# A change to a kernel

A Trainium2 kernel in raw Bass. Each change is traced through the code before it is run; then its result is given, and at the end why.

## The inputs

The reference program's inputs, by name, type and shape:

~~~text
x: float32 [8, 512, 256]
ctx_1024: float32 [8, 512, 256]
mask_1x1xSxS2_bk0: bool [1, 1, 512, 512]
L0_attn_Wq_down: float32 [256, 1024]
L0_attn_Wk_down: float32 [256, 1024]
L0_attn_Wv_down: float32 [256, 1024]
L0_attn_Wq_up_c: float32 [64, 8]
L0_attn_Wq_up_e: float32 [64, 8]
L0_attn_Wk_up_c: float32 [64, 8]
L0_attn_Wk_up_e: float32 [64, 8]
L0_attn_Wv_up: float32 [64, 16]
L0_attn_Wc: float32 [256, 256]
L0_xattn_w_q: float32 [256, 256]
L0_xattn_b_q: float32 [256]
L0_xattn_w_k: float32 [256, 256]
L0_xattn_b_k: float32 [256]
L0_xattn_w_v: float32 [256, 256]
L0_xattn_b_v: float32 [256]
L0_xattn_w_o: float32 [256, 256]
L0_xattn_b_o: float32 [256]
L0_ffn_router_w: float32 [256, 8]
L0_ffn_router_b: float32 [8]
L0_ffn_w1: float32 [8, 256, 1024]
L0_ffn_b1: float32 [8, 1024]
L0_ffn_w2: float32 [8, 1024, 256]
L0_ffn_b2: float32 [8, 256]
~~~

## The kernel

This version passes the check below. Parts that the changes do not touch are left out, as marked.

~~~python
import concourse.bass as bass
from concourse import mybir
from contextlib import ExitStack
F32 = mybir.dt.float32
F32R = mybir.dt.float32r
BF16 = mybir.dt.bfloat16
I32 = mybir.dt.int32
U8 = mybir.dt.uint8
ALU = mybir.AluOpType
ACT = mybir.ActivationFunctionType
AX = mybir.AxisListType
P = 128
B, S, C = 8, 512, 256
H, DH = 16, 16
LAT = 64
TT = S // P
KT = C // P
GROUPS, GH = 4, 4
PAIRS = H // 2
TURNS = 2 * B
NG = TURNS * GROUPS
SPAN = 16 * GROUPS
KEY_ROW = 3
SHIFT_ROW = 63
P1_ROWS = 63
ST_ROWS = 64
VW = DH + 1
VROW = H * VW + 16
BIG = float(2 ** 30)
EPS = 1e-5
E_N, DFF, CAP = 8, 1024, 512
NT = B * TT
NTOK = B * S
ROW = C + E_N
AHEAD = 13
ORDER = {"pv": 0, "st": 1, "p1": 2}
M_KINDS = ("xt", "qk", "v", "mt", "og", "ot", "y", "xt3", "lg", "bo")
def is_cross(t):
    return t >= B
def turned_by_vector(s):
    return s[0] == "qk" and s[1] == 0 and s[3] == 1
def pooled(s):
    return s[0] == "qk" and (not is_cross(s[1]) or s[2] == 0) and not turned_by_vector(s)
def high_first(s):
    return s[0] in ("xt", "ot") or (s[0] == "qk" and is_cross(s[1]) and s[2] == 1) or by_scalar(s)
def by_scalar(s):
    return s[0] == "xt3" or (s[0] in ("qk", "v") and is_cross(s[1]) and (s[0] == "v" or s[2] == 0))
def second_reader(s):
    return high_first(s) and not by_scalar(s)
def program():
    at = {}
    def put(u, *step):
        at.setdefault(u, []).append(step)
# ... lines 54 to 70 left out
        far, near, own, after = (SPAN * (t + i) for i in (-2, -1, 0, 1))
# ... lines 72 to 116 left out
def ordinals(steps, of):
    place = {}
    for s in steps:
        if of(s):
            place[s] = len(place)
    return place
STEPS = program()
M = ordinals(STEPS, lambda s: s[0] in M_KINDS)
BY_M = sorted(M, key=M.get)
HI = ordinals(STEPS, high_first)
FREED = ordinals([s[1:] if s[0] == "rest" else s for s in STEPS if not (s[0] in M_KINDS and second_reader(s))],
                 lambda s: s[0] in M_KINDS and not by_scalar(s))
PO = ordinals(STEPS, pooled)
def attention(nc, x_in, x1, x_out, table, dram, ident, identb, logits):
    ctx = ExitStack()
    with ctx:
        def sb(n, shape, dt):
            return ctx.enter_context(nc.sbuf_tensor(n, shape, dt))
        def sem(n):
            return ctx.enter_context(nc.semaphore(n))
# ... lines 137 to 194 left out
        ps_p1 = ctx.enter_context(nc.psum_tensor("ps_p1", [P, 3, S], F32))
        ps_st = ctx.enter_context(nc.psum_tensor("ps_st", [P, 2, S], F32))
        ps_o = ctx.enter_context(nc.psum_tensor("ps_o", [P, S], F32))
        ps_m = ctx.enter_context(nc.psum_tensor("ps_m", [P, 2, S], F32))
# ... lines 199 to 251 left out
        STACK_DMAS = 12
        MASK_LINKS = 9
        x_v = [a.rearrange("(b t p) c -> b p t c", b=B, p=P) for a in (x_in, x1, x_out, table)]
        key_dram = nc.dram_tensor("key_mask", [1, S], F32).ap()
        def width(g, kt):
            return 0 if is_cross(g // GROUPS) else kt * P
        def keys_of(g, qt):
            return S if is_cross(g // GROUPS) else (qt + 1) * P
        def p1_tile(n):
            return n % 2, n // 2 % TT, n // 8
        def evicted(engine, s):
            if by_scalar(s):
                engine.wait_ge(h_done, HI[s] + 1)
            else:
                engine.wait_ge(m_free, FREED[s] + 1)
        def rope_of(s):
            return rope2 if PO[s] in (1, 3, 5) else rope
        def m_bank(s):
            return ps_m[:, M[s] % 2, :]
        turned = [ps_st[:, 0, :], ps_st[:, 1, :], ps_o[:, :]]
        def head_order(w):
            return w.rearrange("p (r d j) -> p r d j", r=2, d=DH)
        def head_from(bank):
            return bank.rearrange("p (j r d) -> p r d j", r=2, d=DH)
        block = ctx.enter_context(nc.Block())
        @block.sync
        def _(sp):
            def xload(t):
                if t > 0:
                    sp.wait_ge(xn_ready, t)
                if is_cross(t):
                    sp.wait_ge(stored, 16 * (t - B + 1))
                sp.dma_start(xin[:, :, :], x_v[t // B][t % B]).then_inc(x_loaded, 16)
# ... lines 285 to 301 left out
            for s in STEPS:
# ... lines 303 to 373 left out
                elif kind == "key":
# ... lines 375 to 377 left out
                    for r in range(2):
                        row = 64 * r + KEY_ROW
                        sp.dma_start(kst[row:row + 1, buf, :, :].bitcast(F32),
                                     key_dram.unsqueeze(1).to_broadcast([1, PAIRS, S])).then_inc(key_row, 16)
            sp.wait_ge(stored, 16 * TURNS)
            sp.wait_ge(rows_stored, 16 * B)
        @block.gpsimd
        def _(pool):
# ... lines 386 to 394 left out
            def link(ins):
                chain[0] += 1
                ins.then_inc(pool_chain, 1)
                pool.wait_ge(pool_chain, chain[0])
            def deviation(i):
                v, y, a = (lnw[:, i, k, :] for k in range(3))
                link(nc.gpsimd.tensor_scalar(out=v, in0=mv[:, i, :, 1], scalar1=1.0, scalar2=EPS, op0=ALU.mult, op1=ALU.add))
                link(nc.gpsimd.tensor_tensor(out=y, in0=v, in1=half_neg[:, :], op=ALU.pow))
                link(nc.gpsimd.tensor_tensor(out=a, in0=y, in1=y, op=ALU.mult))
                link(nc.gpsimd.tensor_tensor(out=a, in0=a, in1=v, op=ALU.mult))
                link(nc.gpsimd.tensor_scalar(out=a, in0=a, scalar1=-0.5, scalar2=1.5, op0=ALU.mult, op1=ALU.add))
                link(nc.gpsimd.tensor_tensor(out=y, in0=y, in1=a, op=ALU.mult))
            def normalize(x, i, done):
                for t in range(TT):
                    last = nc.gpsimd.tensor_scalar(out=xn[:, t, :], in0=x[:, t, :], scalar1=mv[:, i, t, 0:1],
                                                   scalar2=lnw[:, i, 1, t:t + 1], op0=ALU.subtract, op1=ALU.mult)
                last.then_inc(done, 1)
            def split(hi, lo, src, done):
                link(nc.gpsimd.tensor_scalar(out=hi, in0=src, scalar1=1.0, scalar2=0.0, op0=ALU.mult, op1=ALU.add))
                nc.gpsimd.tensor_tensor(out=lo, in0=src, in1=hi.bitcast(F32), op=ALU.subtract).then_inc(done, 1)
            def run(steps):
                for s in steps:
# ... lines 417 to 441 left out
                    elif kind == "rotate" and pooled(("qk",) + s[1:]):
                        s = ("qk",) + s[1:]
                        t, side, r = s[1:]
                        if is_cross(t):
                            pool.wait_ge(h_done, HI[s] + 1)
                            link(nc.gpsimd.tensor_tensor(out=rope[:, r, :], in0=rope[:, r, :], in1=some_key[:, :], op=ALU.mult))
                        else:
# ... lines 449 to 501 left out
            def fold(i):
                pe.wait_ge(down_loaded[i], 16)
                for half in range(2):
                    for j in range(4):
                        pair = 4 * half + j
                        last = nc.tensor.matmul(ps_p1[32 * j:32 * j + 32, i, half * C:(half + 1) * C], up[:, i, :],
                                                down[i][:, pair * C:(pair + 1) * C], start=True, stop=True)
                last.then_inc(prep_mm, 1)
            def turn_weights(i):
                pe.wait_ge(prep_raw, i + 1)
                for ct in range(KT):
                    for half in range(2):
                        at = ct * C + half * P
                        last = nc.tensor.transpose(turned[i][:, at:at + P], folded[i][:, half * C + ct * P:half * C + ct * P + P], ident[:, :])
                last.then_inc(prep_turned, 1)
            def three(out, w, wsl, x_h, x_l, xsl, x_first):
                n = 0
                for kt in range(KT):
                    for wp, xp in ((0, x_h), (0, x_l), (1, x_h)):
                        a, c = w(wp, kt)[:, wsl], xp[:, kt, xsl]
                        last = nc.tensor.matmul(out, c if x_first else a, a if x_first else c,
                                                start=(n == 0), stop=(n == 3 * KT - 1))
                        n += 1
                return last
            def keep_busy(bank, n):
                for _ in range(n):
                    nc.tensor.matmul(bank, identb[:, :], lower_t[:, 0, :], start=True, stop=True)
# ... lines 529 to 705 left out
        @block.scalar
        def _(act):
            def clear(buf):
                for rows, value, done in ((kst, zero, kst_zero), (qst, unit, qst_ones)):
                    for half in range(2):
                        nc.scalar.activation(rows[:, buf, 4 * half:4 * half + 4, :], value[:, :].unsqueeze(2).to_broadcast([P, 4, S]),
                                             ACT.Copy).then_inc(done, 1)
            def raw(i):
                act.wait_ge(prep_mm, i + 1)
                nc.scalar.activation(folded[i], ps_p1[:, i, :], ACT.Copy).then_inc(prep_raw, 1)
            def high_qk(i):
                act.wait_ge(prep_turned, i + 1)
                for ct in range(KT):
                    last = nc.scalar.activation(head_order(wqk[:, 0, i, ct, :]), head_from(turned[i][:, ct * C:(ct + 1) * C]), ACT.Copy)
                last.then_inc(prep_hi, 1)
            act.wait_ge(zero_made, 2)
            clear(0)
            raw(0)
# ... lines 724 to 729 left out
            def step(s):
                kind = s[0]
                if kind == "st":
                    g, kt, j = s[1:]
                    i, n = 16 * g + 4 * kt + j, S - width(g, kt)
                    act.wait_ge(st_ready, i + 1)
                    nc.scalar.activation(probs[:, kt, j, 0:n], ps_st[:, i % 2, 0:n], ACT.Exp,
                                         scale=float(DH) ** -0.5).then_inc(exp_done, 1)
                elif kind == "pv" and s[2:] == (TT - 1, GH - 1):
                    g = s[1]
                    act.wait_ge(pv_done, g + 1)
                    if g > 0:
                        act.wait_ge(m_ready, M[("og", g - 1)] + 1)
                    nc.scalar.activation(oraw[:, :], ps_o[:, :], ACT.Copy).then_inc(o_raw, 1)
                elif high_first(s):
                    bank = m_bank(s)
                    act.wait_ge(m_ready, M[s] + 1)
                    if kind == "xt":
                        nc.scalar.activation(xt_h[:, s[2], :], bank, ACT.Copy).then_inc(h_done, 1)
                    elif kind == "ot":
                        nc.scalar.activation(ot_h[:, s[2], :], bank, ACT.Copy).then_inc(h_done, 1)
                    elif kind == "xt3":
                        t, k = s[1:]
                        if t > B:
                            act.wait_ge(m_ready, M[("lg", t - 1, 1)] + 1)
                        elif k == 0:
                            act.wait_ge(m_ready, M[("bo",)] + 1)
                            act.wait_ge(w_ready, 3)
                        nc.scalar.activation(xnt[:, k, :], bank, ACT.Copy).then_inc(h_done, 1)
                    elif kind == "v":
                        t = s[1]
                        act.wait_ge(pv_done, GROUPS * (t - 1))
                        for i in range(2):
                            out = vals[:, t % 2, 2 * s[2] + i, 0:H * VW].rearrange("p (h e) -> p h e", e=VW)[:, :, 0:DH]
                            last = nc.scalar.activation(out, bank[:, i * C:(i + 1) * C].rearrange("p (h d) -> p h d", h=H), ACT.Copy)
                        last.then_inc(h_done, 1)
                    elif kind == "qk" and s[2] == 0:
                        t, side, r = s[1:]
                        act.wait_ge(q_pool, PO[s] - 1)
                        nc.scalar.activation(rope[:, r, :], bank, ACT.Identity, bias=bqk[:, side, r:r + 1]).then_inc(h_done, 1)
                    else:
                        t, side, r = s[1:]
                        act.wait_ge(stacked, 16 * STACK_DMAS * t)
                        nc.scalar.activation(qk_h[:, side, r, :], bank, ACT.Identity, bias=bqk[:, side, r:r + 1]).then_inc(h_done, 1)
            for s in STEPS[:first]:
                step(s)
            act.wait_ge(prep_turned, 3)
            nc.scalar.activation(wv[:, 0, :, :], turned[2].rearrange("p (a c) -> p a c", a=KT), ACT.Copy).then_inc(prep_hi, 1)
            act.wait_ge(wc_loaded, 16)
            nc.scalar.activation(wo[:, 0, :, :], wc_raw.rearrange("p (a c) -> p a c", a=KT), ACT.Copy).then_inc(prep_hi, 1)
            clear(1)
            for s in STEPS[first:scores]:
                step(s)
            act.wait_ge(prep_lo, 4)
            act.wait_ge(mask_chain, MASK_LINKS)
            act.wait_ge(key_stored, 16)
            act.wait_ge(small_loaded, 80)
            for k in range(KT):
                last = nc.scalar.activation(bv_wide[:, k, :], half_neg[:, 0:1].to_broadcast([P, P]), ACT.Identity, bias=bv[:, k:k + 1], scale=0.0)
# ... lines 789 to 792 left out
        def _(dve):
            chain = [0]
            def link(ins):
                chain[0] += 1
                ins.then_inc(dve_chain, 1)
                dve.wait_ge(dve_chain, chain[0])
            links = [0]
            def mask_link(ins, waits=True):
                links[0] += 1
                ins.then_inc(mask_chain, 1)
                if waits:
                    dve.wait_ge(mask_chain, links[0])
            def run(steps):
                for s in steps:
                    kind = s[0]
                    if kind in ("ln", "ln3"):
# ... lines 809 to 822 left out
                        for tt in range(TT):
                            last = nc.vector.bn_aggr(mv[:, i, tt, :], stats[:, i, tt, :])
                        last.then_inc(done, 1)
                        if kind == "ln3" and t == TURNS - 1:
                            dve.wait_ge(last_deviation, 1)
# ... lines 828 to 831 left out
                    elif kind == "p1":
# ... lines 833 to 842 left out
                        if is_cross(g // GROUPS):
                            nc.vector.tensor_reduce(mx[:, g % 2, at:at + 1], bank, AX.X, ALU.max).then_inc(max_done, 1)
                        else:
                            nc.vector.tensor_tensor_reduce(out=bank, in0=bank, in1=tri[:, S - keys:S], scale=1.0, scalar=-3.0e38,
                                                           op0=ALU.add, op1=ALU.max,
                                                           accum_out=mx[:, g % 2, at:at + 1]).then_inc(max_done, 1)
                    if kind == "rest":
                        s = s[1:]
# ... lines 851 to 855 left out
                    if high_first(s):
                        dve.wait_ge(h_done, HI[s] + 1)
                    if kind in ("xt", "ot"):
                        hi, lo = (xt_h, xt_l) if kind == "xt" else (ot_h, ot_l)
                        nc.vector.tensor_tensor(out=lo[:, s[2], :], in0=bank, in1=hi[:, s[2], :].bitcast(F32),
                                                op=ALU.subtract).then_inc(m_free, 1)
                    elif kind == "qk":
                        t, side, r = s[1:]
                        if turned_by_vector(s):
# ... lines 865 to 875 left out
                            nc.vector.tensor_tensor(out=qk_l[:, side, r, :], in0=a, in1=qk_h[:, side, r, :].bitcast(F32),
                                                    op=ALU.subtract).then_inc(q_vector, 1)
                            dve.wait_ge(q_vector, side + 1)
                        elif not is_cross(t):
# ... lines 880 to 886 left out
                        else:
                            nc.vector.scalar_tensor_tensor(out=qk_l[:, side, r, :], in0=bank, scalar=bqk[:, side, r:r + 1],
                                                           in1=qk_h[:, side, r, :].bitcast(F32), op0=ALU.add,
                                                           op1=ALU.subtract).then_inc(m_free, 1)
                    elif kind == "v":
                        t = s[1]
# ... lines 893 to 903 left out
                    elif kind == "lg":
                        at = (s[1] - B) * TT + 2 * s[2]
                        nc.vector.tensor_tensor(out=logits[:, at:at + 2, :], in0=bank[:, 0:2 * E_N].rearrange("p (t e) -> p t e", e=E_N),
                                                in1=rb[:, :].unsqueeze(1).to_broadcast([P, 2, E_N]), op=ALU.add).then_inc(m_free, 1)
                    elif kind == "mt":
                        if s[1] > 0:
# ... lines 910 to 933 left out
            def low_qk(i):
                dve.wait_ge(prep_hi, i + 1)
                for ct in range(KT):
                    last = nc.vector.tensor_tensor(out=head_order(wqk[:, 1, i, ct, :]), in0=head_from(turned[i][:, ct * C:(ct + 1) * C]),
                                                   in1=head_order(wqk[:, 0, i, ct, :]).bitcast(F32), op=ALU.subtract)
                last.then_inc(prep_lo, 1)
# ... lines 940 to 963 left out
            nc.vector.tensor_tensor(out=wv[:, 1, :, :], in0=turned[2].rearrange("p (a c) -> p a c", a=KT),
                                    in1=wv[:, 0, :, :].bitcast(F32), op=ALU.subtract).then_inc(prep_lo, 1)
            run(statistics)
            run(STEPS[second:third])
# ... lines 968 to 970 left out
            nc.vector.tensor_tensor(out=wo[:, 1, :, :], in0=wc_raw.rearrange("p (a c) -> p a c", a=KT),
                                    in1=wo[:, 0, :, :].bitcast(F32), op=ALU.subtract).then_inc(prep_lo, 1)
            dve.wait_ge(mask_mm, 3)
            mask_link(nc.vector.tensor_copy(key_mask, ps_o[0:1, :]), False)
            run(STEPS[fourth:])
def mixture(nc, out, table, logits, dram, ident, identb):
    ctx = ExitStack()
    with ctx:
        def sb(n, shape, dt):
            return ctx.enter_context(nc.sbuf_tensor(f"moe_{n}", shape, dt))
        def sem(n):
            return ctx.enter_context(nc.semaphore(f"moe_{n}"))
        FT = DFF // P
        CT = CAP // P
        HI, LO = 32, 16
        HIGH, LOW, HALF = 8, 7, 0.5
# ... lines 987 to 1013 left out
        place_hi = sb("place_hi", [P, E_N, NT], I32)
        place_lo = sb("place_lo", [P, E_N, NT], I32)
        one = sb("one", [P, P], F32)
        before = sb("before", [P, P], BF16)
# ... lines 1018 to 1022 left out
        iota = sb("iota", [P, HI], I32)
        tile_no = sb("tile_no", [P, NT], I32)
        part_no = sb("part_no", [P, 1], F32)
        part_i = sb("part_i", [P, 1], I32)
        hot_hi = sb("hot_hi", [P, 2, NT, HI], BF16)
        hot_lo = sb("hot_lo", [P, 2, NT, LO], BF16)
        hot_id = sb("hot_id", [P, 2, NT, 2, LO], BF16)
# ... lines 1030 to 1035 left out
        w1 = sb("w1", [P, 2, 2, KT, DFF], F32R)
# ... lines 1037 to 1039 left out
        tok = sb("tok", [P, 2, CT, ROW], F32)
        tok_h = sb("tok_h", [P, 2, KT, CAP], F32R)
        tok_l = sb("tok_l", [P, 2, KT, CAP], F32R)
        relu = sb("relu", [P, 2, CAP], F32)
        hid_h = sb("hid_h", [P, 4, CAP], F32R)
        hid_l = sb("hid_l", [P, 4, CAP], F32R)
        part = sb("part", [P, 2, CT, C], F32)
        own = sb("own", [P, 2, CT], F32)
        ps_a = ctx.enter_context(nc.psum_tensor("moe_ps_a", [P, 2, S], F32))
        ps_h = ctx.enter_context(nc.psum_tensor("moe_ps_h", [P, 2, S], F32))
        ps_y = ctx.enter_context(nc.psum_tensor("moe_ps_y", [P, CT, S], F32))
        in_loaded = sem("in_loaded")
        consts = sem("consts")
        pool_chain = sem("pool_chain")
        dve_chain = sem("dve_chain")
        scores_stored = sem("scores_stored")
        scored = sem("scored")
        exp_in = sem("exp_in")
        exp_out = sem("exp_out")
        cnt_ready = sem("cnt_ready")
        cnt_signs = sem("cnt_signs")
        cand_ready = sem("cand_ready")
        same_ready = sem("same_ready")
        cnt_sum = sem("cnt_sum")
        score_turned = sem("score_turned")
        sums_ready = sem("sums_ready")
        begins_ready = sem("begins_ready")
        rank_ready = sem("rank_ready")
        place_turned = sem("place_turned")
        hot_ready = sem("hot_ready")
        id_sum = sem("id_sum")
        id_ready = sem("id_ready")
        id_spread = sem("id_spread")
        ids_ready = sem("ids_ready")
        gathers_begun = sem("gathers_begun")
        first_rows = [sem(f"first_rows_{c}") for c in range(CT)]
        gathered = [sem(f"gathered_{q}") for q in range(2)]
        w_loaded = [sem(f"w_loaded_{q}") for q in range(2)]
        w_high = sem("w_high")
        w_low = sem("w_low")
        t_ready = sem("t_ready")
        own_kept = sem("own_kept")
        t_high = sem("t_high")
        t_free = sem("t_free")
        g_ready = sem("g_ready")
        relu_done = sem("relu_done")
        hid_high = sem("hid_high")
        hid_low = sem("hid_low")
        y_ready = sem("y_ready")
        y_col = sem("y_col")
        weighted = sem("weighted")
        scattered = sem("scattered")
        def hid(buf, e, ft):
            if e == E_N - 1 and ft >= 4:
                term = 0 if buf is hid_h else 1
                return w1[:, (e + 1) % 2, term, (ft - 4) // 2, (ft - 4) % 2 * CAP:((ft - 4) % 2 + 1) * CAP]
            return buf[:, (e * FT + ft) % 4, :]
        block = ctx.enter_context(nc.Block())
        @block.sync
        def _(sp):
            sp.dma_start(b1[:, :, :], dram["b1"]).then_inc(in_loaded, 16)
            sp.dma_start(b2[:, :, :], dram["b2"].partition_broadcast(P)).then_inc(in_loaded, 16)
            def weights(e):
                q = e % 2
                if e >= 2:
                    sp.wait_ge(w_high, 4 * (e - 1))
                    sp.wait_ge(w_low, 4 * (e - 1))
                sp.dma_start(w1r[:, q, :, :], dram["w1"][e].rearrange("(k p) f -> p k f", p=P)).then_inc(w_loaded[q], 16)
                sp.dma_start(w2r[:, q, :, :], dram["w2"][e].rearrange("(k p) f -> p k f", p=P)).then_inc(w_loaded[q], 16)
            weights(0)
# ... lines 1110 to 1113 left out
            for e in range(2, E_N):
                weights(e)
            sp.wait_ge(scattered, 16 * CT * E_N)
        @block.gpsimd
        def _(pool):
# ... lines 1119 to 1136 left out
            def gather(e):
                q = e % 2
                pool.wait_ge(ids_ready, e + 1)
                if e >= 2:
                    pool.wait_ge(t_ready, KT * (e - 1))
                    pool.wait_ge(own_kept, e - 1)
                for c in range(CT):
                    nc.gpsimd.indirect_dma_start(out=tok[:, q, c, :], out_offset=None, in_=table[:, :],
                                                 in_offset=bass.IndirectOffsetOnAxis(ap=ids[:, e, c:c + 1], axis=0)
                                                 ).then_inc(gathered[q] if e > 0 else first_rows[c], 16)
            def scatter(e):
                if e > 0:
                    pool.wait_ge(scattered, 16 * CT * e)
                for c in range(CT):
                    pool.wait_ge(weighted, CT * e + (c + 1))
                    nc.gpsimd.indirect_dma_start(out=out[:, :], out_offset=bass.IndirectOffsetOnAxis(ap=ids[:, e, c:c + 1], axis=0),
                                                 in_=part[:, e % 2, c, :], in_offset=None, compute_op=ALU.add).then_inc(scattered, 16)
# ... lines 1154 to 1162 left out
        def _(pe):
            pe.wait_ge(scored, 1)
            for h in range(2):
                last = nc.tensor.transpose(ps_a[:, 0, h * P:(h + 1) * P], logits[:, h * NT // 2:(h + 1) * NT // 2, :].rearrange("p t e -> p (t e)"), ident[:, :])
            last.then_inc(score_turned, 1)
            pe.wait_ge(same_ready, 1)
            for k in range(HIGH + LOW):
                if k > 0:
                    pe.wait_ge(cand_ready, k + 1)
                nc.tensor.matmul(ps_h[:, 0, 0:1], same[:, :], half_all[:, :], start=True, stop=False)
                pe.wait_ge(cnt_signs, k + 1)
                nc.tensor.matmul(ps_h[:, 0, 0:1], same_half[:, :], cnt_sign[:, :], start=False, stop=True)
                pe.wait_ge(cnt_ready, k + 1)
                nc.tensor.matmul(ps_h[:, 0, 1:3], same[:, :], cnt[:, :], start=True, stop=True).then_inc(cnt_sum, 1)
            pe.wait_ge(sums_ready, 1)
            nc.tensor.matmul(ps_h[:, 1, 0:4], same_before[:, :], sums[:, :, :].rearrange("p k h -> p (k h)"), start=True, stop=False)
            for k in range(2):
                nc.tensor.matmul(ps_h[:, 1, 2 * k + 1:2 * k + 2], same[:, :], sums[:, k, 0:1], start=False, stop=(k == 1))
            for h in range(2):
                last = nc.tensor.matmul(ps_h[:, 0, 0:1], same[:, :], sums[:, 0, h:h + 1], start=(h == 0), stop=(h == 1))
            last.then_inc(begins_ready, 1)
            pe.wait_ge(rank_ready, 1)
            for h in range(2):
                last = nc.tensor.transpose(ps_a[:, 1, h * P:(h + 1) * P], rank[:, h, :], ident[:, :])
            last.then_inc(place_turned, 1)
            pe.wait_ge(consts, 1)
            def list_ids(e):
                q = e % 2
                pe.wait_ge(hot_ready, e + 1)
                if e > 0:
                    pe.wait_ge(ids_ready, e)
                if e >= 2:
                    pe.wait_ge(t_free, KT * (e - 1))
                for t in range(NT):
                    last = nc.tensor.matmul(ps_a[0:HI, 0, 0:2 * LO], hot_hi[:, q, t, :], hot_id[:, q, t, :, :].rearrange("p a b -> p (a b)"),
                                            start=(t == 0), stop=(t == NT - 1))
                last.then_inc(id_sum, 1)
            def spread_ids(e):
                pe.wait_ge(id_ready, e + 1)
                nc.tensor.matmul(ps_a[:, 0, 64:64 + LO], spread[:, :], id_tok[:, e % 2, :], start=True, stop=True).then_inc(id_spread, 1)
            def turn_first_tokens():
                pe.wait_ge(ids_ready, 2)
                for c in range(CT):
                    pe.wait_ge(first_rows[c], 16)
                    for k in range(KT):
                        last = nc.tensor.transpose(ps_a[:, k, c * P:(c + 1) * P], tok[:, 0, c, k * P:(k + 1) * P], ident[:, :])
                        if c == CT - 1:
                            last.then_inc(t_ready, 1)
            def turn_tokens(e, k):
                q = e % 2
                pe.wait_ge(gathered[q], 16 * CT * (e // 2 + q))
                if k == 0:
                    pe.wait_ge(ids_ready, min(e + 2, E_N))
                pe.wait_ge(t_free, KT * (e - 1) + k + 1)
                for c in range(CT):
                    last = nc.tensor.transpose(ps_a[:, k, c * P:(c + 1) * P], tok[:, q, c, k * P:(k + 1) * P], ident[:, :])
                last.then_inc(t_ready, 1)
            def hidden(e, ft):
                q, i = e % 2, e * FT + ft
                if i >= 2:
                    pe.wait_ge(relu_done, i - 1)
                    pe.wait_ge(hid_high, i - 1)
                n = 0
                for k in range(KT):
                    if ft == 0:
                        pe.wait_ge(t_free, KT * e + k + 1)
                    for wp, xp in ((0, tok_h), (0, tok_l), (1, tok_h)):
                        last = nc.tensor.matmul(ps_h[:, i % 2, :], w1[:, q, wp, k, ft * P:(ft + 1) * P], xp[:, q, k, :],
                                                start=(n == 0), stop=(n == 3 * KT - 1))
                        n += 1
                last.then_inc(g_ready, 1)
            def result(e, ft):
                q, i = e % 2, e * FT + ft
                pe.wait_ge(hid_low, i + 1)
                if ft == 0 and e > 0:
                    pe.wait_ge(weighted, CT * e)
                for c in range(CT):
                    at = slice(c * P, (c + 1) * P)
                    for n, (xp, wp) in enumerate(((hid_h, 0), (hid_h, 1), (hid_l, 0))):
                        last = nc.tensor.matmul(ps_y[:, c, 0:C], hid(xp, e, ft)[:, at], w2[:, q, wp, ft, :],
                                                start=(ft == 0 and n == 0), stop=(ft == FT - 1 and n == 2))
                last.then_inc(y_ready, 1)
            def last_results():
                e = E_N - 1
                q = e % 2
                pe.wait_ge(weighted, CT * e)
                for c in range(CT):
                    at = slice(c * P, (c + 1) * P)
                    for ft in range(FT):
                        if c == 0:
                            pe.wait_ge(hid_low, e * FT + ft + 1)
                        for n, (xp, wp) in enumerate(((hid_h, 0), (hid_h, 1), (hid_l, 0))):
                            last = nc.tensor.matmul(ps_y[:, c, 0:C], hid(xp, e, ft)[:, at], w2[:, q, wp, ft, :],
                                                    start=(ft == 0 and n == 0), stop=(ft == FT - 1 and n == 2))
                    last.then_inc(y_col, 1)
            def keep_busy(n):
                for _ in range(n):
                    nc.tensor.matmul(ps_y[:, CT - 1, :], same[:, :], above[:, :, :].rearrange("p h k -> p (h k)").bitcast(BF16),
                                     start=True, stop=True)
            list_ids(0)
            spread_ids(0)
            keep_busy(9)
            list_ids(1)
            spread_ids(1)
            turn_first_tokens()
            keep_busy(2)
            for e in range(E_N - 1):
                pe.wait_ge(w_low, 4 * e + 2)
                for ft in range(FT):
                    hidden(e, ft)
                    if ft == 2:
                        pe.wait_ge(w_low, 4 * e + 4)
                    if ft >= 2:
                        result(e, ft - 2)
                    if e + 2 < E_N and ft == 2:
                        list_ids(e + 2)
                    if e + 2 < E_N and ft == 4:
                        spread_ids(e + 2)
                    if e + 1 < E_N and ft >= FT - KT:
                        turn_tokens(e + 1, ft - (FT - KT))
                result(e, FT - 2)
                result(e, FT - 1)
            pe.wait_ge(w_low, 4 * E_N)
            for ft in range(FT):
                hidden(E_N - 1, ft)
            last_results()
        @block.scalar
        def _(act):
            act.wait_ge(exp_in, 1)
            nc.scalar.activation(logits[:, :, :], logits[:, :, :], ACT.Exp).then_inc(exp_out, 1)
            for k in range(HIGH + LOW):
                act.wait_ge(cand_ready, k + 1)
                with nc.allow_low_precision("sums of 256 signs are even and exact"):
                    nc.scalar.activation(sign[:, :, :], high[:, :, :] if k < HIGH else score[:, :, :], ACT.Sign, bias=cand[:, 1:2], scale=-1.0,
                                         accum_out=cnt_sign[:, :]).then_inc(cnt_signs, 1)
            def high_w(e, part):
                q = e % 2
                if part == 0:
                    act.wait_ge(w_loaded[q], 32 * (e // 2 + 1))
                    if e >= 2:
                        act.wait_ge(y_ready, FT * (e - 1))
                if part < 2:
                    nc.scalar.activation(w1[:, q, 0, part, :], w1r[:, q, part, :], ACT.Copy).then_inc(w_high, 1)
                else:
                    at = slice((part - 2) * FT // 2, (part - 1) * FT // 2)
                    nc.scalar.activation(w2[:, q, 0, at, :], w2r[:, q, at, :], ACT.Copy).then_inc(w_high, 1)
            def high_tokens(e, k):
                act.wait_ge(t_ready, KT * e + (k + 1))
                nc.scalar.activation(tok_h[:, e % 2, k, :], ps_a[:, k, :], ACT.Copy).then_inc(t_high, 1)
            for part in range(4):
                high_w(0, part)
            act.wait_ge(in_loaded, 32)
            for k in range(KT):
                high_tokens(0, k)
            for e in range(E_N):
                for ft in range(FT):
                    i = e * FT + ft
                    act.wait_ge(g_ready, i + 1)
                    if i >= 2:
                        act.wait_ge(hid_low, i - 1)
                    nc.scalar.activation(relu[:, i % 2, :], ps_h[:, i % 2, :], ACT.Relu, bias=b1[:, e, ft:ft + 1]).then_inc(relu_done, 1)
                    if i >= 4:
                        act.wait_ge(y_ready, min(i - 3, (E_N - 1) * FT))
                    nc.scalar.activation(hid(hid_h, e, ft), ps_h[:, i % 2, :], ACT.Relu, bias=b1[:, e, ft:ft + 1]).then_inc(hid_high, 1)
                    if e + 1 < E_N and 1 <= ft <= 4:
                        high_w(e + 1, ft - 1)
                    if e + 1 < E_N and ft >= FT - KT:
                        high_tokens(e + 1, ft - (FT - KT))
        @block.vector
        def _(dve):
            n = [0]
            def link(ins):
                n[0] += 1
                ins.then_inc(dve_chain, 1)
                dve.wait_ge(dve_chain, n[0])
            link(nc.vector.tensor_reduce(top[:, :], logits[:, :, :], AX.X, ALU.max))
            nc.vector.tensor_tensor(out=logits[:, :, :], in0=logits[:, :, :], in1=top[:, :].unsqueeze(2).to_broadcast([P, NT, E_N]),
                                    op=ALU.subtract).then_inc(exp_in, 1)
            with nc.allow_low_precision("zeros and ones"):
                link(nc.vector.tensor_reduce(own_row[:, :], identb[:, :].rearrange("p (t e) -> p e t", e=E_N), AX.X, ALU.max))
            link(nc.vector.tensor_copy(same[:, :].rearrange("p (t e) -> p t e", e=E_N), own_row[:, :].unsqueeze(1).to_broadcast([P, P // E_N, E_N])))
            nc.vector.memset(half_all[:, :], float(NT * P // 2 // (P // E_N)))
            nc.vector.tensor_scalar(out=same_half[:, :], in0=same[:, :], scalar1=-HALF, scalar2=None, op0=ALU.mult).then_inc(same_ready, 1)
# ... lines 1346 to 1425 left out
            def places(some):
                link(nc.vector.tensor_scalar(out=place[:, some, :], in0=ps_a[:, 1, 0:2 * P].rearrange("p (t e) -> p e t", e=E_N)[:, some, :],
                                             scalar1=-1.0, scalar2=None, op0=ALU.add))
                link(nc.vector.tensor_scalar(out=place_hi[:, some, :], in0=place[:, some, :], scalar1=4, scalar2=None, op0=ALU.arith_shift_right))
                link(nc.vector.tensor_scalar(out=place_lo[:, some, :], in0=place[:, some, :], scalar1=LO - 1, scalar2=None, op0=ALU.bitwise_and))
            places(slice(0, 1))
            def one_hots(e):
                q = e % 2
                if e >= 2:
                    dve.wait_ge(id_sum, e - 1)
                hi, lo = (v[:, e, :].unsqueeze(2) for v in (place_hi, place_lo))
                nc.vector.tensor_tensor(out=hot_hi[:, q, :, :], in0=hi.to_broadcast([P, NT, HI]),
                                        in1=iota[:, :].unsqueeze(1).to_broadcast([P, NT, HI]), op=ALU.is_equal)
                link(nc.vector.tensor_tensor(out=hot_lo[:, q, :, :], in0=lo.to_broadcast([P, NT, LO]),
                                             in1=iota[:, 0:LO].unsqueeze(1).to_broadcast([P, NT, LO]), op=ALU.is_equal))
                nc.vector.tensor_tensor(out=hot_id[:, q, :, 0, :], in0=hot_lo[:, q, :, :],
                                        in1=tile_no[:, :].unsqueeze(2).to_broadcast([P, NT, LO]), op=ALU.mult)
                nc.vector.tensor_scalar(out=hot_id[:, q, :, 1, :], in0=hot_lo[:, q, :, :], scalar1=part_no[:, 0:1], scalar2=None,
                                        op0=ALU.mult).then_inc(hot_ready, 1)
            def take_ids(e):
                q = e % 2
                dve.wait_ge(id_sum, e + 1)
                link(nc.vector.tensor_copy(id_part[:, q, :], ps_a[0:HI, 0, LO:2 * LO]))
                nc.vector.scalar_tensor_tensor(out=id_tok[:, q, :], in0=ps_a[0:HI, 0, 0:LO], scalar=float(P), in1=id_part[:, q, :],
                                               op0=ALU.mult, op1=ALU.add).then_inc(id_ready, 1)
            def column_ids(e):
                q = e % 2
                dve.wait_ge(id_spread, e + 1)
                link(nc.vector.tensor_tensor(out=id_wide[:, q, :].rearrange("p (j c) -> p j c", j=4),
                                             in0=ps_a[:, 0, 64:64 + LO].rearrange("p (j c) -> p j c", j=4),
                                             in1=quarter[:, :].unsqueeze(2).to_broadcast([P, 4, 4]), op=ALU.mult))
                with nc.allow_low_precision("one of four is not zero"):
                    nc.vector.tensor_reduce(ids[:, e, :], id_wide[:, q, :].rearrange("p (j c) -> p c j", j=4), AX.X,
                                            ALU.add).then_inc(ids_ready, 1)
            def low_w(e, part):
                q = e % 2
                dve.wait_ge(w_high, 4 * e + part + 1)
                if part < 2:
                    out_, raw, hi = w1[:, q, 1, part, :], w1r[:, q, part, :], w1[:, q, 0, part, :]
                else:
                    at = slice((part - 2) * FT // 2, (part - 1) * FT // 2)
                    out_, raw, hi = w2[:, q, 1, at, :], w2r[:, q, at, :], w2[:, q, 0, at, :]
                nc.vector.tensor_tensor(out=out_, in0=raw, in1=hi.bitcast(F32), op=ALU.subtract).then_inc(w_low, 1)
            def low_tokens(e, k):
                dve.wait_ge(t_high, KT * e + (k + 1))
                if k == 0:
                    nc.vector.tensor_copy(own[:, e % 2, :], tok[:, e % 2, :, C + e]).then_inc(own_kept, 1)
                nc.vector.tensor_tensor(out=tok_l[:, e % 2, k, :], in0=ps_a[:, k, :], in1=tok_h[:, e % 2, k, :].bitcast(F32),
                                        op=ALU.subtract).then_inc(t_free, 1)
            def weigh_bias(e, c):
                if c == 0:
                    dve.wait_ge(own_kept, e + 1)
                    if e >= 2:
                        dve.wait_ge(scattered, 16 * CT * (e - 1))
                last = nc.vector.tensor_scalar(out=part[:, e % 2, c, :], in0=b2[:, e, :], scalar1=own[:, e % 2, c:c + 1],
                                               scalar2=None, op0=ALU.mult)
                if c == CT - 1:
                    link(last)
            dve.wait_ge(in_loaded, 32)
            one_hots(0)
            take_ids(0)
            column_ids(0)
            places(slice(1, E_N))
            one_hots(1)
            take_ids(1)
            column_ids(1)
            dve.wait_ge(gathers_begun, 1)
            for half in range(2):
                low_w(0, half)
            for k in range(KT):
                low_tokens(0, k)
            for half in range(2, 4):
                low_w(0, half)
            for e in range(E_N):
                for ft in range(FT):
                    i = e * FT + ft
                    dve.wait_ge(relu_done, i + 1)
                    dve.wait_ge(hid_high, i + 1)
                    nc.vector.tensor_tensor(out=hid(hid_l, e, ft), in0=relu[:, i % 2, :], in1=hid(hid_h, e, ft).bitcast(F32),
                                            op=ALU.subtract).then_inc(hid_low, 1)
                    if e == 0 and ft == 0:
                        one_hots(2)
                    if ft == 2:
                        weigh_bias(e, 0)
                        weigh_bias(e, 1)
                    if ft == 5:
                        weigh_bias(e, 2)
                        weigh_bias(e, 3)
                    if e + 3 < E_N and ft == 5:
                        one_hots(e + 3)
                    if e + 2 < E_N and ft == 3:
                        take_ids(e + 2)
# ... lines 1518 to 1532 left out
    def arr(k):
        return np.asarray(inputs[k])
    def stack_order(w):
        v = w.reshape(w.shape[:-1] + (PAIRS, 2, DH))
        n = v.ndim
        return v.transpose(tuple(range(n - 3)) + (n - 2, n - 1, n - 3)).reshape(w.shape)
# ... lines 1539 to 1562 left out
def decoder_layer(nc, dram, out):
    with ExitStack() as ctx:
        ident = ctx.enter_context(nc.sbuf_tensor("ident", [P, P], F32))
        identb = ctx.enter_context(nc.sbuf_tensor("identb", [P, P], BF16))
        logits = ctx.enter_context(nc.sbuf_tensor("logits", [P, NT, E_N], F32))
        made = ctx.enter_context(nc.semaphore("ident_made"))
        with nc.Block() as block:
            @block.gpsimd
            def _(pool):
                nc.gpsimd.memset(ident[:, :], 0.0).then_inc(made, 1)
                nc.gpsimd.memset(identb[:, :], 0.0).then_inc(made, 1)
                pool.wait_ge(made, 2)
                for t in (ident, identb):
                    nc.gpsimd.affine_select(out=t[:, :], in_=t[:, :], compare_op=ALU.not_equal, fill=1.0, base=0,
                                            pattern=[[-1, P]], channel_multiplier=1).then_inc(made, 1)
                pool.wait_ge(made, 4)
        x1 = nc.dram_tensor("x_after_self", [NTOK, C], F32).ap()
        table = nc.dram_tensor("rows_with_scores", [NTOK, ROW], F32).ap()
        attention(nc, dram["x"], x1, out, table, dram, ident, identb, logits)
        mixture(nc, out, table, logits, dram, ident, identb)
def kernel(**inputs):
# ... lines 1584 to 1588 left out
    for name, a in layout(inputs).items():
        arrays[f"in_{name}_dram"] = a
        dram[name] = nc.dram_tensor(f"in_{name}_dram", a.shape, mybir.dt.from_np(a.dtype), kind="ExternalInput").ap()
    out = nc.dram_tensor("out_dram", [NTOK, C], F32, kind="ExternalOutput").ap()
# ... lines 1593 to 1596 left out
~~~

## The check

Each version is built for the chip and then run in the instruction-level simulator with its race detector on. The run must end, and the outputs must be finite and agree with the reference within bounds. A version can fail by a data race, a semaphore race, a deadlock, NaN or inf, wrong values, a read of memory that it has not written, or a refusal by the build. The simulator fills memory that was never written with NaN and refuses most reads of bytes that still belong to an earlier tile. The race detector takes semaphore waits and drains, with what follows from them, as order. Queue order serves between TensorE's matmuls and transposes, except in the row-tile case below; on another engine it does not order a compute instruction's write after an earlier compute instruction's read, whatever the distance. It also counts as data races, when nothing orders them, two engines on one PSUM bank and 32-partition quadrant, reads included; two matmuls from different row tiles of one tiling mode into one bank and quadrant; and two Pool instructions in which different Q7 cores both read or both write the same 16 partitions, the cores being counted from each operand's start partition. A wait on an engine's compute instruction covers its earlier compute instructions. Most reads of SBUF or PSUM bytes last written under another tensor's name are refused, padding included.

## Change 1, to the kernel above

~~~diff
--- before.py
+++ after.py
@@ -1067,6 +1067,9 @@
         rank_ready = sem("rank_ready")
         place_turned = sem("place_turned")
         hot_ready = sem("hot_ready")
+        lo_first = sem("lo_first")
+        part_first = sem("part_first")
+        hot_half = sem("hot_half")
         id_sum = sem("id_sum")
         id_ready = sem("id_ready")
         id_spread = sem("id_spread")
@@ -1188,12 +1191,18 @@
             pe.wait_ge(consts, 1)
             def list_ids(e):
                 q = e % 2
-                pe.wait_ge(hot_ready, e + 1)
+                if e == 0:
+                    pe.wait_ge(part_first, 1)
+                    pe.wait_ge(hot_half, 1)
+                else:
+                    pe.wait_ge(hot_ready, e + 1)
                 if e > 0:
                     pe.wait_ge(ids_ready, e)
                 if e >= 2:
                     pe.wait_ge(t_free, KT * (e - 1))
                 for t in range(NT):
+                    if e == 0 and t == NT // 2:
+                        pe.wait_ge(hot_ready, 1)
                     last = nc.tensor.matmul(ps_a[0:HI, 0, 0:2 * LO], hot_hi[:, q, t, :], hot_id[:, q, t, :, :].rearrange("p a b -> p (a b)"),
                                             start=(t == 0), stop=(t == NT - 1))
                 last.then_inc(id_sum, 1)
@@ -1204,10 +1213,11 @@
                 pe.wait_ge(ids_ready, 2)
                 for c in range(CT):
                     pe.wait_ge(first_rows[c], 16)
+                    half, at = c // 2, c % 2 * P
                     for k in range(KT):
-                        last = nc.tensor.transpose(ps_a[:, k, c * P:(c + 1) * P], tok[:, 0, c, k * P:(k + 1) * P], ident[:, :])
-                        if c == CT - 1:
-                            last.then_inc(t_ready, 1)
+                        last = nc.tensor.transpose(ps_a[:, half, k * 2 * P + at:k * 2 * P + at + P], tok[:, 0, c, k * P:(k + 1) * P], ident[:, :])
+                    if c % 2 == 1:
+                        last.then_inc(t_ready, 1)
             def turn_tokens(e, k):
                 q = e % 2
                 pe.wait_ge(gathered[q], 16 * CT * (e // 2 + q))
@@ -1231,6 +1241,25 @@
                                                 start=(n == 0), stop=(n == 3 * KT - 1))
                         n += 1
                 last.then_inc(g_ready, 1)
+            def first_hidden():
+                for half in range(2):
+                    at = slice(half * CAP // 2, (half + 1) * CAP // 2)
+                    for ft in range(2):
+                        n = 0
+                        for wp, xp in ((0, tok_h), (1, tok_h), (0, tok_l)):
+                            for k in range(KT):
+                                if k == 0 and ft == 0:
+                                    if xp is tok_l:
+                                        pe.wait_ge(t_free, half + 1)
+                                    else:
+                                        pe.wait_ge(t_high, half + 1)
+                                if wp == 1:
+                                    pe.wait_ge(w_low, k + 1)
+                                last = nc.tensor.matmul(ps_h[:, ft, at], w1[:, 0, wp, k, ft * P:(ft + 1) * P], xp[:, 0, k, at],
+                                                        start=(n == 0), stop=(n == 3 * KT - 1))
+                                n += 1
+                        if half == 1:
+                            last.then_inc(g_ready, 1)
             def result(e, ft):
                 q, i = e % 2, e * FT + ft
                 pe.wait_ge(hid_low, i + 1)
@@ -1266,10 +1295,14 @@
             spread_ids(1)
             turn_first_tokens()
             keep_busy(2)
+            pe.wait_ge(w_high, 2)
+            first_hidden()
             for e in range(E_N - 1):
-                pe.wait_ge(w_low, 4 * e + 2)
+                if e > 0:
+                    pe.wait_ge(w_low, 4 * e + 2)
                 for ft in range(FT):
-                    hidden(e, ft)
+                    if e > 0 or ft >= 2:
+                        hidden(e, ft)
                     if ft == 2:
                         pe.wait_ge(w_low, 4 * e + 4)
                     if ft >= 2:
@@ -1312,8 +1345,12 @@
             for part in range(4):
                 high_w(0, part)
             act.wait_ge(in_loaded, 32)
-            for k in range(KT):
-                high_tokens(0, k)
+            act.wait_ge(lo_first, 1)
+            nc.scalar.activation(hot_id[:, 0, :, 1, :], hot_lo[:, 0, :, :], ACT.Copy, scale=part_no[:, 0:1]).then_inc(part_first, 1)
+            for half in range(2):
+                act.wait_ge(t_ready, half + 1)
+                nc.scalar.activation(tok_h[:, 0, :, half * 2 * P:(half + 1) * 2 * P], ps_a[:, half, :].rearrange("p (k t) -> p k t", k=KT),
+                                     ACT.Copy).then_inc(t_high, 1)
             for e in range(E_N):
                 for ft in range(FT):
                     i = e * FT + ft
@@ -1442,6 +1479,17 @@
                                         in1=tile_no[:, :].unsqueeze(2).to_broadcast([P, NT, LO]), op=ALU.mult)
                 nc.vector.tensor_scalar(out=hot_id[:, q, :, 1, :], in0=hot_lo[:, q, :, :], scalar1=part_no[:, 0:1], scalar2=None,
                                         op0=ALU.mult).then_inc(hot_ready, 1)
+            def first_one_hots():
+                hi, lo = (v[:, 0, :].unsqueeze(2) for v in (place_hi, place_lo))
+                nc.vector.tensor_tensor(out=hot_lo[:, 0, :, :], in0=lo.to_broadcast([P, NT, LO]),
+                                        in1=iota[:, 0:LO].unsqueeze(1).to_broadcast([P, NT, LO]), op=ALU.is_equal).then_inc(lo_first, 1)
+                dve.wait_ge(lo_first, 1)
+                nc.vector.tensor_tensor(out=hot_id[:, 0, :, 0, :], in0=hot_lo[:, 0, :, :],
+                                        in1=tile_no[:, :].unsqueeze(2).to_broadcast([P, NT, LO]), op=ALU.mult)
+                for half, done in enumerate((hot_half, hot_ready)):
+                    at = slice(half * NT // 2, (half + 1) * NT // 2)
+                    nc.vector.tensor_tensor(out=hot_hi[:, 0, at, :], in0=hi[:, at, :].to_broadcast([P, NT // 2, HI]),
+                                            in1=iota[:, :].unsqueeze(1).to_broadcast([P, NT // 2, HI]), op=ALU.is_equal).then_inc(done, 1)
             def take_ids(e):
                 q = e % 2
                 dve.wait_ge(id_sum, e + 1)
@@ -1482,7 +1530,7 @@
                 if c == CT - 1:
                     link(last)
             dve.wait_ge(in_loaded, 32)
-            one_hots(0)
+            first_one_hots()
             take_ids(0)
             column_ids(0)
             places(slice(1, E_N))
@@ -1492,8 +1540,12 @@
             dve.wait_ge(gathers_begun, 1)
             for half in range(2):
                 low_w(0, half)
-            for k in range(KT):
-                low_tokens(0, k)
+            for half in range(2):
+                at = slice(half * 2 * P, (half + 1) * 2 * P)
+                dve.wait_ge(t_high, half + 1)
+                nc.vector.tensor_tensor(out=tok_l[:, 0, :, at], in0=ps_a[:, half, :].rearrange("p (k t) -> p k t", k=KT),
+                                        in1=tok_h[:, 0, :, at].bitcast(F32), op=ALU.subtract).then_inc(t_free, 1)
+            nc.vector.tensor_copy(own[:, 0, :], tok[:, 0, :, C]).then_inc(own_kept, 1)
             for half in range(2, 4):
                 low_w(0, half)
             for e in range(E_N):
~~~

### Trace

1. Hunks in diff order.
 - Three semaphores: `lo_first`, `part_first`, `hot_half`.
 - PE `list_ids`: for e = 0, waits on `part_first` and `hot_half`, then on `hot_ready` at t = 16 (NT = 32).
 - PE `turn_first_tokens`: `ps_a` bank becomes `half = c // 2`, column `k*256 + c%2*128`; `t_ready` rises at c = 1 and c = 3.
 - PE `first_hidden`: writes column halves of `ps_h` banks 0 and 1, reads `w1[:, 0]`, `tok_h`, `tok_l`; increments `g_ready` twice.
 - PE main loop: `w_high` wait added; e = 0 skips its `w_low` wait and `hidden(0, 0)`, `hidden(0, 1)`.
 - ACT: writes `hot_id[:, 0, :, 1, :]`, then `tok_h` in token halves.
 - DVE: `first_one_hots` replaces `one_hots(0)`; token-half `tok_l`; `own` copied after both halves.

2. One-hot production. DVE writes `hot_lo[:, 0]` with `.then_inc(lo_first, 1)`, waits for 1, then writes `hot_id[:, 0, :, 0, :]`, `hot_hi` tiles 0..15 (`hot_half` = 1) and tiles 16..31 (`hot_ready` = 1). The `hot_id` product carries no increment. Is it covered for PE? `hot_half` sits on a later DVE instruction, and a wait on an engine's compute instruction covers its earlier compute instructions, so yes. Shapes: `hi` is [P, 32, 1], `hi[:, at, :]` is [P, 16, 1], broadcast to [P, 16, 32] against `hot_hi[:, 0, at, :]`, which is [P, 16, 32]. The halves are 0:16 and 16:32.

3. The ACT product. `nc.scalar.activation(hot_id[:, 0, :, 1, :], hot_lo[:, 0, :, :], ACT.Copy, scale=part_no[:, 0:1])` reads `hot_lo` after `act.wait_ge(lo_first, 1)`. Who orders `part_no` before ACT? Its writer is in lines left out. The old `one_hots(0)` read `part_no` on DVE, and between its first instruction and that read stood only a wait on DVE's own chain. The ordering of `part_no` with DVE therefore predates the point where `hot_lo` is now issued, whether Pool or DVE wrote it, and `lo_first` carries it to ACT. That closes it.

4. Legality of that operand. `part_no` is [P, 1] F32. The Trainium skill's ScalarE page gives scale as an immediate or a `[128,1]` per-partition pointer, and its activation-tables page says this holds whichever table is read; it mentions separate operand handling for Copy without a rule against it. Whether the builder adds one is not shown. Values are 0 or a partition number up to 127, exact in BF16. Input and output are both [P, 32, 16].

5. DVE and ACT both write `hot_id[:, 0]` unordered. Do the bytes meet? Per tile the layout is 2 x 16 BF16: DVE fills the first 32 bytes of each 64, ACT the second. They are disjoint, so no common byte exists.

6. PE `list_ids(0)`: t = 0 needs `hot_hi` tile 0, `hot_id` column 0 (`hot_half`) and column 1 (`part_first`). At t = 15 the first half still serves; at t = 16 the `hot_ready` wait comes before the matmul; t = 31 stops the group. For e = 1, `hot_ready` must be 2, which `one_hots(1)` supplies. Reuse: `one_hots(2)` overwrites slot 0 after `id_sum` >= 1. PE reached that only after `part_first`, so ACT's read of `hot_lo` and write of `hot_id` are ordered too.

7. Could the new ACT wait make a cycle? ACT does `high_w(0, 0..3)`, needing `w_loaded[0]` = 32 from SP's unconditional `weights(0)`, then `in_loaded` = 32, then `lo_first`. DVE issues the `lo_first` instruction after `in_loaded`, without waiting for ACT. PE waits for ACT; gathers wait for ids; ACT's next wait, `t_ready`, comes after `part_first`. No cycle.

8. First transposes. `ids_ready` 2 means `places(slice(1, E_N))`, which reads bank 1 and is chained, and `column_ids(1)`, which reads bank 0, are finished.
 - c = 0: bank 0, columns 0 and 256. c = 1: columns 128 and 384, `t_ready` = 1.
 - c = 2: bank 1, columns 0 and 256. c = 3: columns 128 and 384, `t_ready` = 2.
 ACT reads bank 0 while PE writes bank 1; DVE reads bank 0 after `t_high` 1 while ACT may read bank 1. DVE reads bank 1 only after `t_high` 2. No shared bank.

9. Layout: `ps_a[:, half, :]` viewed as [P, 2, 256] goes to `tok_h[:, 0, :, half*256:(half+1)*256]`. For c = 3, k = 1: bank column 384 is k = 1, t = 128, landing at token column 384 = 3 * 128. This is the old destination.

10. Counts. `t_ready`, `t_high` and `t_free` each reach 2 = KT for e = 0. `turn_tokens(1, 0)` rewrites bank 0 on `t_free` >= 1, and half 0 did read bank 0; k = 1 needs 2 and bank 1. `gather(2)` overwrites `tok[:, 0]` after `t_ready` 2 (all eight transposes) and `own_kept` 1 (the copy from `tok[:, 0, :, C]`). That copy follows DVE's `t_high` 2 wait, which traces back to all four `first_rows` waits on PE. `C` equals `C + e` at e = 0. `weigh_bias(0, 0)` still waits for `own_kept` 1.

11. `first_hidden`, by hand.
 - half 0, ft 0: `t_high` 1; (0, tok_h) k = 0, 1 under `w_high` 2; (1, tok_h) k = 0 after `w_low` 1, k = 1 after `w_low` 2; (0, tok_l) after `t_free` 1. n runs 0..5, stop at 5 = 3*2 - 1.
 - half 0, ft 1: the same operands, already ordered.
 - half 1, ft 0: `t_high` 2, then `t_free` 2; the last matmul makes `g_ready` 1. ft 1 makes it 2.
 `w_low` parts 0 and 1 are the `w1` k slices; `tok_h` halves cover both k.

12. Does `start=True` for half 1 destroy half 0 in the same bank? The Trainium skill's PSUM page says it clears bits, not data, over the bank. Half 0's group had already stopped and nothing accumulates there again, so its columns survive. Half 1's later matmuls touch only its own columns, whose bits its first matmul set. The sum order changes only fp32 rounding.

13. `ps_h` readers. Old routing sums were consumed before `rank_ready` and the ids, for which PE waited. ACT's `relu` for i = 0 reads bank 0 after `g_ready` 1 while PE writes bank 1; i = 1 needs `g_ready` 2. `hidden(0, 2)` rewrites bank 0 only after `relu_done` 1 and `hid_high` 1, and `hid_low` does not read PSUM. Clear.

14. Removed waits. The e = 0 `w_low` 2 wait is replaced by `w_low` k + 1 reaching 2 in `first_hidden`. `hidden(0, 0)` also held the `t_free` waits; `first_hidden` ends at `t_free` 2. At ft = 2 PE waits for `w_low` 4; DVE reaches `low_w(0, 2..3)` after the token halves with only `w_high` ahead, and ACT did all four parts earlier. No stall.

15. Weighing. The riskiest new access is ACT's read of `part_no` with its write into `hot_id`; `act.wait_ge(lo_first, 1)` and PE's `pe.wait_ge(part_first, 1)` close it. What remains is an unseen builder rule about a pointer scale on Copy, which would be a refusal. The printed lines show no fault, so the forecast is a pass.

Verdict before the run: it passes the check (chance of passing: 87 in 100).

### Result

The version passed the check. It also gave the right result on a Trainium2 chip.

## Why change 1 passed

A near version failed with a data race:

~~~text
PsumBankConflict: PSUM bank conflict (core 0): Activation READ(moe_ps_a) and the earlier PE WRITE(moe_ps_a) both use PSUM bank 0, partitions 0-31, and nothing orders them: the earlier instruction is PE instruction #5131 and engine Activation is only synchronized with PE instructions through #5127.
Prior Instruction I-23683 :  PE Matmult wait:S[moe_first_rows_3]>=16 out=[dt.float32@moe_ps_a_set+384:[[1024, 128], [1, 128]]] in=[dt.float32@ident_set:[[128, 128], [1, 128]], dt.float32@moe_tok_set+792:[[2112, 128], [1, 128]]] start_tensor_calc=True stop_tensor_calc=True is_transpose=True tile_size=(128, 128) tile_position=(0, 0)  update:S[moe_t_ready]++1
[cut]
~~~

From that version to this one (the hunks that bear on the fault; 3 others are left out):

~~~diff
--- before.py
+++ after.py
@@ -1217,10 +1214,9 @@
                 for c in range(CT):
                     pe.wait_ge(first_rows[c], 16)
+                    half, at = c // 2, c % 2 * P
                     for k in range(KT):
-                        last = nc.tensor.transpose(ps_a[:, k, c * P:(c + 1) * P], tok[:, 0, c, k * P:(k + 1) * P], ident[:, :])
-                        if c == CT // 2 - 1:
-                            last.then_inc(turned_half, 1)
-                        if c == CT - 1:
-                            last.then_inc(t_ready, 1)
+                        last = nc.tensor.transpose(ps_a[:, half, k * 2 * P + at:k * 2 * P + at + P], tok[:, 0, c, k * P:(k + 1) * P], ident[:, :])
+                    if c % 2 == 1:
+                        last.then_inc(t_ready, 1)
             def turn_tokens(e, k):
                 q = e % 2
@@ -1357,10 +1348,8 @@
             act.wait_ge(lo_first, 1)
             nc.scalar.activation(hot_id[:, 0, :, 1, :], hot_lo[:, 0, :, :], ACT.Copy, scale=part_no[:, 0:1]).then_inc(part_first, 1)
-            for k in range(KT):
-                act.wait_ge(turned_half, k + 1)
-                nc.scalar.activation(tok_h[:, 0, k, 0:CAP // 2], ps_a[:, k, 0:CAP // 2], ACT.Copy).then_inc(high_half, 1)
-            for k in range(KT):
-                act.wait_ge(t_ready, k + 1)
-                nc.scalar.activation(tok_h[:, 0, k, CAP // 2:CAP], ps_a[:, k, CAP // 2:CAP], ACT.Copy).then_inc(t_high, 1)
+            for half in range(2):
+                act.wait_ge(t_ready, half + 1)
+                nc.scalar.activation(tok_h[:, 0, :, half * 2 * P:(half + 1) * 2 * P], ps_a[:, half, :].rearrange("p (k t) -> p k t", k=KT),
+                                     ACT.Copy).then_inc(t_high, 1)
             for e in range(E_N):
                 for ft in range(FT):
~~~

The easiest place to break was letting ScalarE start on the first tokens while TensorE is still transposing later ones. ScalarE now reads a whole bank, `ps_a[:, half, :]`, after `act.wait_ge(t_ready, half + 1)`. TensorE puts c = 0, 1 in bank 0 and c = 2, 3 in bank 1 through `half, at = c // 2, c % 2 * P`, and raises `t_ready` only at `c % 2 == 1`. So the transposes that run beside the bank 0 read write bank 1.

The near version split by k: `ps_a[:, k, c * P:(c + 1) * P]`. `turned_half` rose at c = 1, yet c = 2 and c = 3 returned to the same banks. The message names the write at offset 384 behind `moe_first_rows_3`, which is c = 3, k = 0 in bank 0. ScalarE was ordered only through #5127, four instructions before #5131, which is c = 1, k = 0. The reader is likely the copy of `ps_a[:, k, 0:CAP // 2]` at k = 0.

The columns differed, but the deciding rule, in the check's text, the message and the Trainium skill's PSUM page alike, goes by bank and quadrant, reads included. The skill adds that such a collision on the chip is an error and that colliding reads mostly get wrong data; no chip run of the near version is shown. This version did give the right result on the chip.

The trace in hindsight. Step 8 decided it: eight transposes mapped to two banks, then "No shared bank." Steps 10 and 12 close the rest of the regrouping, the reused counts and the second `start=True` in one bank.

Step 3 rested on the unseen writer of `part_no`, arguing from the old order in `one_hots(0)`. Step 13 took the consumption of the old routing sums in `ps_h` from lines left out. Step 4 left open a builder rule on a pointer scale with Copy; the pass settles that this build accepts it, and the chip result shows it computes rightly there. The simulator pass reports no race on the other two.

To carry over. When a PSUM hand-off is split so that a reader starts while TensorE still fills the rest, check that the remaining writes fall in another bank (or other quadrants); separate columns of one bank are not enough.
